# A change to a kernel

A Trainium2 kernel in raw Bass. Each change is traced through the code before it is run; then its result is given, and at the end why.

## The inputs

From the reference program:

~~~python
kernel_name = 'mk_conv_preact_d2_conv_nhwc768_r2_94e408'
~~~

The reference program's inputs, by name, type and shape:

~~~text
x: float32 [4, 32, 32, 384]
L0_conv_in_proj_w: float32 [384, 384]
L0_conv_conv_w: float32 [192, 1, 3, 3]
L0_conv_conv_b: float32 [192]
L0_conv_x_proj_w: float32 [4, 56, 192]
L0_conv_dt_projs_w: float32 [4, 192, 24]
L0_conv_dt_projs_b: float32 [4, 192]
L0_conv_A_logs: float32 [768, 16]
L0_conv_Ds: float32 [768]
L0_conv_out_norm_g: float32 [192]
L0_conv_out_norm_b: float32 [192]
L0_conv_out_proj_w: float32 [384, 192]
L1_conv_w_qkv: float32 [384, 1152]
L1_conv_b_qkv: float32 [1152]
L1_conv_w_proj: float32 [384, 384]
L1_conv_b_proj: float32 [384]
L1_conv_rel_pos_h: float32 [95, 32]
L1_conv_rel_pos_w: float32 [95, 32]
~~~

## The kernel

This version passes the check below. Parts that the changes do not touch are left out, as marked.

~~~python
from contextlib import ExitStack
import concourse.bass as bass
from concourse import mybir
P = 128
B, IMG, C = 4, 32, 384
L = IMG * IMG
CT = C // P
HALF = L // 2
DI, NST, RANK, DIRS = 192, 16, 24, 4
SEQ = DIRS * DI // P
XT = 64
ITEMS = SEQ * NST
NH, HD = 12, 32
HG = P // HD
GROUPS = NH // HG
QB = L // P
STEPS = QB * HG
REL = 2 * IMG - 1
ATT_SCALE = float(HD) ** -0.5
GN_EPS = 1e-5
LN_EPS = 1e-5
SMALL = 2.0 ** -7
DT_AT, EXP_AT, LN_AT, SERIES_AT, SERIES_END_AT, THIRD_AT, PICK_AT, DELTA_AT, DU_AT = 6, 7, 9, 7, 8, 11, 9, 11, 13
C_LAG, ACC_LAG = 3, 5
A_LOG_MAX = 80.0
TILE_ORDER = [0, 3, 1, 4, 2, 5]
F32 = mybir.dt.float32
BF16 = mybir.dt.bfloat16
U8 = mybir.dt.uint8
ALU = mybir.AluOpType
ACT = mybir.ActivationFunctionType
AX_X = mybir.AxisListType.X
KEPT = {
    "group_mean": (3 * P, C), "ident": (P, P), "to_low": (P, P), "to_high": (P, P), "turn": (P, P),
    "chan_mean": (P, P), "head_rows": (NH, C), "rel_h": (P, REL * HG), "rel_w": (P, REL * HG),
}
SCAN_MATS = {"w_in": (3 * P, C), "w_xdbl": (3 * P, 2 * P), "w_dt": (P, SEQ * P)}
ATT_MATS = {"w_qkv": (3 * P, 3 * C), "cos": (P, L), "sin": (P, L)}
TAIL_MATS = {"w_out": (2 * P, C), "w_proj": (3 * P, C)}
COLS = {
    "conv_w": 2 * 9, "conv_b": 2, "dt_b": SEQ, "a_log": SEQ * NST, "skip": 2 * DIRS,
    "norm_g": 2, "norm_b": 2, "b_qkv": 9, "b_proj": 3,
}
class Signal:
    def __init__(self, sem, per_image, unit=1):
        self.sem, self.per_image, self.unit = sem, per_image, unit
    def after(self, b, n):
        return n * self.unit
def build(nc, x, mats, cols, sel_in, onehot, out):
    ctx = ExitStack()
    with ctx:
        def sb(name, shape, dt=F32):
            return ctx.enter_context(nc.sbuf_tensor(name, shape, dt))
        def signal(name, per_image, unit=1):
            return Signal(ctx.enter_context(nc.semaphore(name)), per_image, unit)
        X = sb("residual", [P, CT, L])
        XN = sb("normed", [P, CT, L])
        W = {}
        for name, (rows, width) in (KEPT | TAIL_MATS).items():
            W[name] = sb(name, [min(rows, P), max(rows // P, 1), width])
        COL = {name: sb(name, [P, width]) for name, width in COLS.items()}
        one = sb("one", [P, 1])
        eps = sb("eps", [P, 1])
        a_neg = sb("a_neg", [P, SEQ * NST])
        a_low = sb("a_low", [P, SEQ * NST])
        a_inf = sb("a_inf", [P, SEQ * NST])
        skip_sum = sb("skip_sum", [P, 2])
        bk_scaled = sb("bk_scaled", [P, GROUPS])
        bn = sb("bn", [P, CT, 2, 6])
        mv = sb("mv", [P, CT, 2])
        gs = sb("gs", [P, CT, 2])
        g_tmp = sb("g_tmp", [P, CT])
        g_rstd = sb("g_rstd", [P, CT])
        neg_max = sb("neg_max", [P, 4])
        row_sum = sb("row_sum", [P, QB, NH])
        M0 = -(-max(sum(max(rows // P, 1) * width for rows, width in ATT_MATS.values()),
                    sum(max(rows // P, 1) * width for rows, width in SCAN_MATS.values()) + 3 * NST * P // 2) // HALF)
        arena = sb("arena", [P, M0 * HALF + 34 * L])
        PS = ctx.enter_context(nc.psum_tensor("PS", [P, 8 * HALF], F32))
        def banks(k, n=2):
            return PS[:, k * HALF:(k + n) * HALF]
        PADDED = PS[:, 2 * HALF:2 * HALF + (IMG // 2 + 2) * IMG]
        def place_mats(which, at):
            for name, (rows, width) in which.items():
                k = max(rows // P, 1)
                W[name] = arena[:, at:at + k * width].rearrange("p (k c) -> p k c", k=k)
                at += k * width
            return at
        at = place_mats(SCAN_MATS, 0)
        SEL = arena[0:3 * 2 * NST, at:at + 3 * NST * P // 2].bitcast(BF16).rearrange("p (s c) -> p s c", c=P)
        place_mats(ATT_MATS, 0)
        def from_mats(k, n=1):
            o = M0 * HALF + k * L
            return arena[:, o:o + n * L].rearrange("p (n l) -> p n l", n=n)
        U, YSB, ZS, DTS = from_mats(0, 3), from_mats(3, 3), from_mats(6, 2), from_mats(8)[:, 0, :]
        BCS = from_mats(9, 2).rearrange("p n l -> p (n l)").bitcast(BF16).rearrange("p (g l) -> p g l", g=4)
        DELTA, DU = from_mats(11, 2), from_mats(13, 2)
        SE, SQ3, SR = [from_mats(15 + k)[:, 0, :] for k in range(3)]
        MASK = from_mats(18)[:, 0, 0:L // 4].bitcast(U8)
        R3, R_HC = 3, 4
        HS, DA, BSB, DBU, HC = (from_mats(19, 2), from_mats(21, 3), from_mats(24, R3), from_mats(27, R3),
                                from_mats(30, R_HC))
        CONV = from_mats(19, 2)
        BCP = from_mats(21, 2).rearrange("p n l -> p (n l)").bitcast(BF16)[:, 0:3 * L].rearrange(
            "p (a l) -> p a l", a=3)
        REST = from_mats(23, 2)
        YF, SQ, RSTD = from_mats(11, 2), from_mats(13, 2), from_mats(15)[:, 0, :]
        QX, KX = from_mats(19, HG), from_mats(23, HG)
        V = from_mats(0, 3).rearrange("p n l -> p (n l)").rearrange("p (t c) -> p t c", t=QB)
        OT = from_mats(3, 3)
        PR = from_mats(6, 2)
        QKC = from_mats(8, 3)
        RELC = from_mats(30, 4).rearrange("p (g a) l -> p g a l", g=2)
        PT = from_mats(11, 8).rearrange("p n l -> p (n l)").rearrange("p (s j t q) -> p s j t q", s=2, j=HG, t=QB)
        RAW = [from_mats(k)[:, 0, h * HALF:(h + 1) * HALF] for k in (27, 17) for h in range(2)]
        RT1, RT2 = [from_mats(28 + k)[:, 0, :].rearrange("p (s l) -> p s l", s=2) for k in range(2)]
        OUT = from_mats(27, 3)
        RT = from_mats(10)[:, 0, :]
        columns = signal("columns_loaded", 0, 16)
        consts = signal("consts_loaded", 0, 16)
        prep = signal("consts_prepared", 0)
        a_exp = ctx.enter_context(nc.semaphore("a_exp"))
        image_done = ctx.enter_context(nc.semaphore("image_done"))
        clearing = ctx.enter_context(nc.semaphore("clearing"))
        image_open = ctx.enter_context(nc.semaphore("image_open"))
# ... lines 126 to 130 left out
        out_stored = ctx.enter_context(nc.semaphore("out_stored"))
        conv_input_done = ctx.enter_context(nc.semaphore("conv_input_done"))
# ... lines 133 to 152 left out
        bcs_loaded = signal("bcs_loaded", 12, 16)
        bslot_full = signal("bslot_full", ITEMS + SEQ)
        bslot_free = signal("bslot_free", ITEMS + SEQ)
        cslot_full = signal("cslot_full", ITEMS)
        soft_e = signal("soft_e", SEQ)
# ... lines 158 to 166 left out
        scan_done = signal("scan_done", ITEMS)
        hc_ready = signal("hc_ready", ITEMS)
        acc_done = signal("acc_done", ITEMS)
        y_saved = signal("y_saved", 3)
# ... lines 171 to 208 left out
        def steps(eng, sig, b):
            count = [0]
            def link(ins):
                count[0] += 1
                ins.then_inc(sig.sem, 1)
                eng.wait_ge(sig.sem, sig.after(b, count[0]))
            return link
        per_image = range(x_loaded.sem.num, act_step.sem.num + 1)
        def leave_image(eng, b):
            eng.sem_inc(image_done, 1)
            eng.wait_ge(image_open, b + 1)
        PREPARED = [(0, "q"), (0, "k"), (1, "q"), (2, "q"), (1, "k"), (2, "k")]
        PLACE = {(0, "q"): 0, (0, "k"): 1, (1, "q"): 0, (2, "q"): 2, (1, "k"): 1, (2, "k"): 1}
        JOBS = [[(kind, n) for kind in ("proj", "turn", "rel") for n in range(4)],
# ... lines 223 to 226 left out
        START = [(m, ()) for m in range(5)] + [(5, (0,)), (6, ()), (7, (1,)), (8, (2,)), (9, (3,)), (10, (4,)),
                                               (11, (5,)), (None, (6, 7))]
        JOB_AT = [{2 + m * 7 // 5: m for m in range(len(JOBS[1]))}, {6 + 4 * m: m for m in range(len(JOBS[2]))}, {}]
        ROPE_FOR, REL_FOR = [4, 10, 12], [4, 12, 12]
        def job_bank(phase, m):
            return 7 if phase else 4 + m % 4
        def last_use(n):
            return n - 4 if n < 6 else n - 2
        LATE = [("sums", 0), ("norm", 0, 0), ("norm", 1, 0), ("sums", 1), ("norm", 0, 1), ("norm", 1, 1),
                ("next",), None, None, ("sums", 2), ("norm", 2, 0), ("proj", 0, 0), ("proj", 1, 0), ("proj", 2, 0)]
        LATE_AT = {2 * m + 2: job for m, job in enumerate(LATE) if job}
        def norm_count(g, h):
            return 2 * h + g + 1 if g < 2 else 5 + h
        N_COLUMNS = len(COLS) + 1
        LATER = [name for name in KEPT if name != "group_mean"]
        N_CONST = len(LATER) + len(TAIL_MATS)
        block = ctx.enter_context(nc.Block())
        @block.sync
        def _(sp):
            def load_mats(which, sig):
                for name in which:
                    rows = which[name][0]
                    at = W[name][:, :, :] if name in KEPT or name in TAIL_MATS else W[name]
                    sp.dma_start(at, mats[name].rearrange("(k p) c -> p k c", k=max(rows // P, 1))
                                 ).then_inc(sig.sem, 16)
            def load_scan(i, sig):
                sp.dma_start(XN[:, :, :], x[bass.ds(i, 1), :, :].rearrange("o (k p) l -> p (o k) l", p=P)
                             ).then_inc(sig.sem, 16)
                load_mats(SCAN_MATS, sig)
                sp.dma_start(SEL, sel_in).then_inc(sig.sem, 16)
# ... lines 257 to 265 left out
            with sp.Fori(0, B) as b:
# ... lines 267 to 269 left out
                for part, ready in enumerate((bc_hi, bc_mid, bc_split)):
                    sp.wait_ge(ready.sem, ready.after(b, 1))
                    for g in range(4):
                        sp.dma_start(BCS[32 * part:32 * part + 32, g, :], BCP[32 * g:32 * g + 32, part, :]
                                     ).then_inc(bcs_loaded.sem, 16)
                sp.wait_ge(acc_done.sem, acc_done.after(b, ITEMS))
                load_mats(ATT_MATS, att_loaded)
                for j in range(HG):
                    sp.dma_start(KX[HD:3 * HD, j, :], onehot).then_inc(onehot_loaded.sem, 16)
                def operands(g, j):
                    rows = slice(HD * j, HD * j + HD)
                    return [(QX[0:HD, j, :], QKC[rows, PLACE[g, "q"], :]),
                            (KX[0:HD, j, :], QKC[rows, PLACE[g, "k"], :]),
                            (QX[HD:2 * HD, j, :], RELC[j::HG, g // 2, 0, :]),
                            (QX[2 * HD:3 * HD, j, :], RELC[j::HG, g // 2, 1, :])]
# ... lines 285 to 308 left out
        def _(pe):
            pe.wait_ge(columns.sem, 16 * N_COLUMNS)
            def half_product(dst, h, pairs):
                for k, (lhs, rhs) in enumerate(pairs):
                    last = pe.matmul(dst, lhs, rhs(h), start=(k == 0), stop=(k == len(pairs) - 1))
                return last
            def product(dst, pairs):
                for h in range(2):
                    for k, (lhs, rhs) in enumerate(pairs):
                        last = pe.matmul(dst[:, h * HALF:(h + 1) * HALF], lhs, rhs(h),
                                         start=(k == 0), stop=(k == len(pairs) - 1))
                return last
            def flat(ap):
                return lambda h: ap[:, h * HALF:(h + 1) * HALF]
            def turned(ap):
                return lambda h: ap.rearrange("p (w h) -> p h w", h=IMG)[:, h * (IMG // 2):(h + 1) * (IMG // 2), :]
            def group_stats(ready, done, n, bank):
                pe.wait_ge(ready.sem, n)
                for m in range(CT):
                    near = [k for k in range(CT) if abs(k - m) <= 1]
                    for k in near:
                        last = pe.matmul(PS[:, bank * HALF + 2 * m:bank * HALF + 2 * m + 2],
                                         W["group_mean"][:, k, m * P:(m + 1) * P], mv[:, k, :],
                                         start=(k == near[0]), stop=(k == near[-1]), skip_group_check=True)
                last.then_inc(done.sem, 1)
            group_stats(first_gn[0], first_gn[1], 1, 7)
            pe.wait_ge(xn_first.sem, 1)
            pe.wait_ge(first_mats.sem, first_mats.after(0, len(SCAN_MATS) + 1))
            xn = [flat(XN[:, k, :]) for k in range(CT)]
            def conv_input():
                product(banks(4), [(W["w_in"][:, k, 0:P], xn[k]) for k in range(CT)]).then_inc(conv_input_done, 1)
            conv_input()
            with pe.Fori(0, B) as b:
                pe.wait_ge(pads_zero.sem, pads_zero.after(b, 1))
                for part, row, first_row, n_rows in ((0, 1, 0, 15), (0, 16, 15, 2), (1, 0, 15, 16), (1, 16, 31, 1)):
                    for k in range(CT):
                        last = pe.matmul(PADDED[XT * part:XT * part + XT, row * IMG:(row + n_rows) * IMG],
                                         W["w_in"][:, k, P:DI], XN[:, k, first_row * IMG:(first_row + n_rows) * IMG],
                                         start=(k == 0), stop=(k == CT - 1), skip_group_check=True)
                last.then_inc(xh_psum.sem, 1)
                for c0, rows, bank in ((DI, P, 0), (DI + P, XT, 6)):
                    last = product(banks(bank)[0:rows, :],
                                   [(W["w_in"][:, k, c0:c0 + rows], xn[k]) for k in range(CT)])
                last.then_inc(z_psum.sem, 1)
                def x_proj(which, k):
                    for h in range(2):
                        last = pe.matmul(banks(4 + 2 * which + h, 1), W["w_xdbl"][:, k, which * P:(which + 1) * P],
                                         U[:, k, h * HALF:(h + 1) * HALF], start=(k == 0), stop=(k == 2),
                                         skip_group_check=True)
                    return last
                slot = [0]
                def b_slot():
                    if slot[0]:
                        pe.wait_ge(bslot_free.sem, bslot_free.after(b, slot[0]))
                    slot[0] += 1
                def dt_product(s):
                    b_slot()
                    t = TILE_ORDER[s]
                    product(banks(0), [(W["w_dt"][:, 0, t * P:(t + 1) * P], flat(DTS))]
                            ).then_inc(bslot_full.sem, 1)
                def broadcast(dst, i, c):
                    s, n = divmod(i, NST)
                    t = TILE_ORDER[s]
                    return product(dst, [(SEL[:, (t % 3) * NST + n, :], flat(BCS[0:96, 2 * (t // 3) + c, :]))])
                def c_product(i):
                    if i >= 2:
                        pe.wait_ge(hc_ready.sem, hc_ready.after(b, i - 1))
                    broadcast(banks(2 + 2 * (i % 2)), i, 1).then_inc(cslot_full.sem, 1)
                def accumulate(i):
                    pe.wait_ge(hc_ready.sem, hc_ready.after(b, i + 1))
                    pair, k = divmod(i, 2 * NST)
                    if k == 0 and pair:
                        pe.wait_ge(y_saved.sem, y_saved.after(b, pair))
                    for h in range(2):
                        last = pe.matmul(banks(6)[:, h * HALF:(h + 1) * HALF], W["ident"][:, 0, :],
                                         HC[:, i % R_HC, h * HALF:(h + 1) * HALF],
                                         start=(k == 0), stop=(k == 2 * NST - 1), skip_group_check=True)
                    last.then_inc(acc_done.sem, 1)
                pe.wait_ge(z_read.sem, z_read.after(b, 1))
                pe.wait_ge(u_ready.sem, u_ready.after(b, 1))
                x_proj(0, 0)
                x_proj(1, 0)
                pe.wait_ge(u_ready.sem, u_ready.after(b, 2))
                x_proj(0, 1)
                x_proj(0, 2).then_inc(xdbl_psum.sem, 1)
                x_proj(1, 1)
# ... lines 395 to 398 left out
                pe.wait_ge(bcs_loaded.sem, bcs_loaded.after(b, 12))
                for i in range(ITEMS):
                    s, n = divmod(i, NST)
                    b_slot()
                    broadcast(banks(0), i, 0).then_inc(bslot_full.sem, 1)
                    if n == DT_AT and s < SEQ - 1:
                        dt_product(s + 1)
                    if i >= C_LAG:
                        c_product(i - C_LAG)
                    if i >= ACC_LAG:
                        accumulate(i - ACC_LAG)
                def bank(k, h):
                    return banks(2 * k + h, 1)
                low, high, idn = W["to_low"][:, 0, :], W["to_high"][:, 0, :], W["ident"][:, 0, :]
                def add_sums(dst, h, lhs, rhs, start=False, stop=False):
                    return pe.matmul(dst, lhs, rhs(h), start=start, stop=stop, skip_group_check=True)
                for i in range(ITEMS, ITEMS + ACC_LAG):
                    if i - C_LAG < ITEMS:
                        c_product(i - C_LAG)
                    accumulate(i - ACC_LAG)
                    if i == ITEMS:
                        pe.wait_ge(bslot_free.sem, bslot_free.after(b, ITEMS + SEQ))
                        for h in range(2):
                            add_sums(bank(0, h), h, idn, flat(YSB[:, 0, :]), start=True)
                    elif i == ITEMS + 1:
                        for h in range(2):
                            add_sums(bank(0, h), h, low, turned(YSB[:, 1, :]))
                    elif i == ITEMS + 2:
                        pe.wait_ge(hc_ready.sem, hc_ready.after(b, ITEMS - 1))
                        for h in range(2):
                            add_sums(bank(1, h)[0:XT, :], h, idn[:, 0:XT], flat(YSB[:, 1, :]), start=True)
                pe.wait_ge(y_saved.sem, y_saved.after(b, 3))
                for h in range(2):
                    add_sums(bank(0, h), h, high, turned(YSB[:, 2, :]), stop=True)
                    add_sums(bank(1, h)[0:XT, :], h, low[:, 0:XT], turned(YSB[:, 2, :]), stop=True
                             ).then_inc(y_psum.sem, 1)
                cm = W["chan_mean"][:, 0, :]
                for h in range(2):
                    pe.wait_ge(yf_ready.sem, yf_ready.after(b, h + 1))
                    half_product(bank(2, h), h, [(cm, flat(YF[:, 0, :])), (cm[0:XT, :], flat(YF[0:XT, 1, :]))]
                                 ).then_inc(mean_psum.sem, 1)
                for h in range(2):
                    pe.wait_ge(sq_ready.sem, sq_ready.after(b, h + 1))
                    half_product(bank(3, h), h, [(cm, flat(SQ[:, 0, :])), (cm[0:XT, :], flat(SQ[0:XT, 1, :]))]
                                 ).then_inc(var_psum.sem, 1)
                for h in range(2):
                    pe.wait_ge(yg_ready.sem, yg_ready.after(b, h + 1))
                    for m in range(CT):
                        last = half_product(bank(m, h), h, [
                            (W["w_out"][:, 0, m * P:(m + 1) * P], flat(YF[:, 0, :])),
                            (W["w_out"][0:XT, 1, m * P:(m + 1) * P], flat(YF[0:XT, 1, :]))])
                        last.then_inc(op_psum.sem, 1)
                group_stats(gn_stats, gn_psum, 1, 6)
                pe.wait_ge(xn_ready.sem, xn_ready.after(b, 1))
                pe.wait_ge(att_loaded.sem, att_loaded.after(b, len(ATT_MATS)))
                def value_product(t, k):
                    if t >= 4 and k == 0:
                        pe.wait_ge(v_saved.sem, v_saved.after(b, t - 3))
                    last = pe.matmul(banks(t % 4, 1)[:, 0:C], XN[:, k, t * P:(t + 1) * P],
                                     W["w_qkv"][:, k, 2 * C:3 * C], start=(k == 0), stop=(k == CT - 1))
                    if k == CT - 1:
                        last.then_inc(v_psum.sem, 1)
                job_saved = {"proj": raw_saved, "turn": sin_done, "rel": rel_saved}
                def job(phase, m, blocks=()):
                    kind, n = JOBS[phase][m]
                    between = [(t, k) for t in blocks for k in range(CT)]
                    if phase or m >= 4:
                        before, k = JOBS[0][m - 4] if phase == 0 else \
                            JOBS[phase][m - 1] if m else JOBS[phase - 1][-1]
                        pe.wait_ge(job_saved[before].sem, job_saved[before].after(b, k + 1))
                    dst = banks(job_bank(phase, m), 1)
                    if kind == "proj":
                        tensor, h = divmod(n, 2)
                        g, side = PREPARED[tensor]
                        c0 = "qk".index(side) * C + g * P
                        if n == 1:
                            pe.wait_ge(xn_ready.sem, xn_ready.after(b, 2))
                        half_product(dst, h, [(W["w_qkv"][:, k, c0:c0 + P], xn[k]) for k in range(CT)]
                                     ).then_inc(proj_psum.sem, 1)
                    elif kind == "turn":
                        pe.wait_ge(raw_saved.sem, raw_saved.after(b, n + 1))
                        pe.matmul(dst, W["turn"][:, 0, :], RAW[n if n < 4 else n % 2], start=True, stop=True
                                  ).then_inc(turn_psum.sem, 1)
                    else:
# ... lines 483 to 498 left out
                def scores(s):
                    g, k = divmod(s, STEPS)
                    qb, j = divmod(k, HG)
                    if qb == 0:
                        pe.wait_ge(head_loaded[j].sem, head_loaded[j].after(b, 4 * (g + 1)))
                    if s >= 2:
                        pe.wait_ge(exp_done.sem, exp_done.after(b, s - 1))
                    product(banks(2 * (s % 2)), [(QX[0:3 * HD, j, qb * P:(qb + 1) * P], flat(KX[0:3 * HD, j, :]))]
                            ).then_inc(s_psum.sem, 1)
                def turn_probs(s):
                    pe.wait_ge(exp_done.sem, exp_done.after(b, s + 1))
                    if s:
                        pe.wait_ge(pt_saved.sem, pt_saved.after(b, s))
                    for t in range(QB):
                        last = pe.transpose(banks(4)[:, t * P:(t + 1) * P], PR[:, s % 2, t * P:(t + 1) * P], idn)
                    last.then_inc(pt_psum.sem, 1)
                def weigh(n):
                    g = n // QB
                    pe.wait_ge(pt_saved.sem, pt_saved.after(b, HG * (n + 1)))
                    if n:
                        pe.wait_ge(o_saved.sem, o_saved.after(b, n))
                    for t in range(QB):
                        for j in range(HG):
                            head = HG * g + j
                            last = pe.matmul(banks(6, 1)[HD * j:HD * j + HD, (n % 2) * P:(n % 2 + 1) * P],
                                             V[:, t, head * HD:(head + 1) * HD], PT[:, n % 2, j, t, :],
                                             start=(t == 0), stop=(t == QB - 1), skip_group_check=True)
                    last.then_inc(o_psum.sem, 1)
                def late(job):
# ... lines 528 to 543 left out
                    elif job[0] == "norm":
# ... lines 545 to 549 left out
                        pe.matmul(banks(7, 1), W["head_rows"][0:rows, 0, at:at + P],
                                  RT[0:rows, h * HALF:(h + 1) * HALF],
                                  start=True, stop=True).then_inc(rb_psum.sem, 1)
                    elif job[0] == "next":
                        pe.wait_ge(on_ready.sem, on_ready.after(b, 4))
# ... lines 555 to 562 left out
                def project(m, ks):
                    for k in ks:
                        last = pe.matmul(banks(m, 1), W["w_proj"][:, k, m * P:(m + 1) * P], OT[:, k, HALF:L],
                                         start=(k == 0), stop=(k == CT - 1), skip_group_check=True)
                    return last
# ... lines 568 to 602 left out
        def _(dve):
# ... lines 604 to 609 left out
            dve.tensor_reduce(skip_sum[:, :], sk, AX_X, ALU.add).then_inc(prep.sem, 1)
            dve.tensor_scalar(bk_scaled[:, :], COL["b_qkv"][:, 3:6], ATT_SCALE, None, ALU.mult).then_inc(prep.sem, 1)
            dve.wait_ge(prep.sem, 4)
            dve.wait_ge(first_x.sem, first_x.after(0, 1))
            def half_stats(src, h):
                for k in range(CT):
                    last = dve.bn_stats(bn[:, k, h, :], src[:, k, h * HALF:(h + 1) * HALF])
                return last
            def group_moments(link, stats):
                for k in range(CT):
                    last = dve.bn_aggr(mv[:, k, :], bn[:, k, :, :])
                link(last)
                link(dve.tensor_tensor(g_tmp[:, :], mv[:, :, 0], mv[:, :, 0], ALU.mult))
                dve.tensor_tensor(mv[:, :, 1], mv[:, :, 1], g_tmp[:, :], ALU.add).then_inc(stats.sem, 1)
            def group_variance(link, psum, var, n, bank):
                dve.wait_ge(psum.sem, n)
                link(dve.tensor_copy(gs[:, :, :], PS[:, bank * HALF:bank * HALF + 2 * CT].rearrange(
                    "p (m t) -> p m t", t=2)))
                link(dve.tensor_tensor(g_tmp[:, :], gs[:, :, 0], gs[:, :, 0], ALU.mult))
                link(dve.tensor_tensor(g_tmp[:, :], gs[:, :, 1], g_tmp[:, :], ALU.subtract))
                dve.tensor_scalar(g_tmp[:, :], g_tmp[:, :], GN_EPS, None, ALU.add).then_inc(var.sem, 1)
            def normalise(rstd, n, src, at=slice(0, L)):
                dve.wait_ge(rstd.sem, n)
                for k in range(CT):
                    last = dve.tensor_scalar(XN[:, k, at], src[:, k, at], gs[:, k, 0:1], g_rstd[:, k:k + 1],
                                             ALU.subtract, ALU.mult)
                return last
# ... lines 637 to 642 left out
            with dve.Fori(0, B) as b:
                link = steps(dve, dve_step, b)
                dve.memset(PADDED[0:XT, 0:IMG], 0.0)
                dve.memset(PADDED[XT:P, (IMG // 2 + 1) * IMG:(IMG // 2 + 2) * IMG], 0.0).then_inc(pads_zero.sem, 1)
                grid = banks(4).rearrange("p (h w) -> p h w", h=IMG)
                padded = PADDED.rearrange("p (h w) -> p h w", w=IMG)
                wc = COL["conv_w"]
                for m, src, rows in ((0, grid, IMG), (1, padded, IMG // 2)):
# ... lines 651 to 655 left out
                    for tap in [0, 1, 2, 3, 5, 6, 7, 8]:
# ... lines 657 to 662 left out
                        last = dve.scalar_tensor_tensor(
                            out=dst, in0=src[:, y0 + dy + m:y1 + dy + m, x0 + dx:x1 + dx],
                            scalar=wc[:, 9 * m + tap:9 * m + tap + 1], in1=dst, op0=ALU.mult, op1=ALU.add)
                    last.then_inc(conv_done.sem, 1)
                dve.wait_ge(bc_hi.sem, bc_hi.after(b, 1))
# ... lines 668 to 672 left out
                def soft_series(s):
                    dve.wait_ge(soft_e.sem, soft_e.after(b, s + 1))
                    dve.tensor_scalar(MASK, SE, SMALL, None, ALU.is_lt)
                    dve.scalar_tensor_tensor(out=SQ3, in0=SE, scalar=-1.5, in1=SE, op0=ALU.add,
                                             op1=ALU.mult).then_inc(soft_q2.sem, 1)
                def soft_series_end(s):
                    dve.wait_ge(soft_q2.sem, soft_q2.after(b, s + 1))
                    dve.scalar_tensor_tensor(out=SQ3, in0=SQ3, scalar=3.0, in1=SE, op0=ALU.add,
                                             op1=ALU.mult).then_inc(soft_q.sem, 1)
                def soft_pick(s):
                    dve.wait_ge(soft_ln.sem, soft_ln.after(b, s + 1))
                    dve.wait_ge(soft_q3.sem, soft_q3.after(b, s + 1))
                    dve.copy_predicated(DELTA[:, s % 2, :], MASK, SQ3).then_inc(soft_log.sem, 1)
                def scan(i):
                    s = i // NST
                    dve.wait_ge(da_ready.sem, da_ready.after(b, i + 1))
                    dve.wait_ge(dbu_ready.sem, dbu_ready.after(b, i + 1))
                    if i >= 2:
                        dve.wait_ge(hc_ready.sem, hc_ready.after(b, i - 1))
                    step = 1 if TILE_ORDER[s] < 3 else -1
                    dve.tensor_tensor_scan(HS[:, i % 2, ::step], DA[:, i % 3, ::step], DBU[:, i % R3, ::step],
                                           0.0, ALU.mult, ALU.add).then_inc(scan_done.sem, 1)
                def times_c(i):
                    dve.wait_ge(scan_done.sem, scan_done.after(b, i + 1))
                    dve.wait_ge(cslot_full.sem, cslot_full.after(b, i + 1))
                    if i >= R_HC:
                        dve.wait_ge(acc_done.sem, acc_done.after(b, i - R_HC + 1))
                    dve.tensor_tensor(HC[:, i % R_HC, :], HS[:, i % 2, :], banks(2 + 2 * (i % 2)), ALU.mult
                                      ).then_inc(hc_ready.sem, 1)
                soft_series(0)
                soft_series_end(0)
                dve.wait_ge(soft_q.sem, soft_q.after(b, 1))
                dve.tensor_scalar(SQ3, SQ3, 1.0 / 3.0, None, ALU.mult).then_inc(soft_q3.sem, 1)
                soft_pick(0)
                dve.wait_ge(soft_log.sem, soft_log.after(b, 1))
                dve.tensor_tensor(DELTA[:, 0, :], DELTA[:, 0, :], SR, ALU.add).then_inc(delta_ready.sem, 1)
                dve.wait_ge(delta_ready.sem, delta_ready.after(b, 1))
                dve.tensor_tensor(DU[:, 0, :], DELTA[:, 0, :], U[:, TILE_ORDER[0] % 3, :], ALU.mult
                                  ).then_inc(du_ready.sem, 1)
                dve.wait_ge(du_ready.sem, du_ready.after(b, 1))
                dve.wait_ge(bslot_free.sem, bslot_free.after(b, 1 + dt_before(0)))
                dve.tensor_tensor(DBU[:, 0, :], DU[:, 0, :], BSB[:, 0, :], ALU.mult).then_inc(dbu_ready.sem, 1)
                for i in range(ITEMS):
                    s, n = divmod(i, NST)
                    scan(i)
                    if i:
                        times_c(i - 1)
                    if s < SEQ - 1 and n == SERIES_AT:
                        soft_series(s + 1)
                    if s < SEQ - 1 and n == SERIES_END_AT:
                        soft_series_end(s + 1)
                    if s < SEQ - 1 and n == PICK_AT:
                        soft_pick(s + 1)
                times_c(ITEMS - 1)
                def half(h):
                    return slice(h * HALF, (h + 1) * HALF)
                def bank(k, h):
                    return banks(2 * k + h, 1)
                for h in range(2):
                    dve.wait_ge(y_psum.sem, y_psum.after(b, h + 1))
                    for m, rows in ((0, P), (1, XT)):
                        last = dve.scalar_tensor_tensor(out=YF[0:rows, m, half(h)], in0=U[0:rows, m, half(h)],
                                                        scalar=skip_sum[0:rows, m:m + 1], in1=bank(m, h)[0:rows, :],
                                                        op0=ALU.mult, op1=ALU.add)
                    last.then_inc(yf_ready.sem, 1)
                for h in range(2):
                    dve.wait_ge(yf_ready.sem, yf_ready.after(b, h + 1))
                    dve.wait_ge(mean_psum.sem, mean_psum.after(b, h + 1))
                    for m, rows in ((0, P), (1, XT)):
                        last = dve.tensor_tensor(YF[0:rows, m, half(h)], YF[0:rows, m, half(h)], bank(2, h)[0:rows, :],
                                                 ALU.subtract)
                    last.then_inc(yc_ready.sem, 1)
                for h in range(2):
                    dve.wait_ge(rstd_ready.sem, rstd_ready.after(b, h + 1))
                    for m, rows in ((0, P), (1, XT)):
                        last = dve.scalar_tensor_tensor(
                            out=YF[0:rows, m, half(h)], in0=YF[0:rows, m, half(h)],
                            scalar=COL["norm_g"][0:rows, m:m + 1],
                            in1=RSTD[0:rows, half(h)], op0=ALU.mult, op1=ALU.mult)
                    link(last)
                    for m, rows in ((0, P), (1, XT)):
                        last = dve.scalar_tensor_tensor(
                            out=YF[0:rows, m, half(h)], in0=YF[0:rows, m, half(h)],
# ... lines 756 to 803 left out
                def save_turned(s):
                    n = s // HG
                    dve.wait_ge(pt_psum.sem, pt_psum.after(b, s + 1))
                    if n >= 2:
                        dve.wait_ge(o_psum.sem, o_psum.after(b, n - 1))
                    dve.tensor_copy(PT[:, n % 2, s % HG, :, :], banks(4).rearrange("p (t q) -> p t q", t=QB)
                                    ).then_inc(pt_saved.sem, 1)
# ... lines 811 to 834 left out
                def invert_sums(which):
                    last_step = (2 * STEPS, 2 * STEPS + STEPS // 2, 3 * STEPS)[which]
                    rows = row_sum[:, :, 0:2 * HG] if which == 0 else \
                        row_sum[:, (which - 1) * QB // 2:which * QB // 2, 2 * HG:3 * HG]
                    dve.wait_ge(exp_done.sem, exp_done.after(b, last_step))
                    dve.reciprocal(rows, rows).then_inc(rs_ready.sem, 1)
                for m in range(len(JOBS[0])):
                    job(0, m)
                for s in range(STEPS * GROUPS):
# ... lines 844 to 847 left out
                    dve.tensor_reduce(neg_max[:, s % 4:s % 4 + 1], banks(2 * (s % 2)), AX_X, ALU.max,
                                      negate=True).then_inc(max_done.sem, 1)
                    if k - 1 in JOB_AT[g]:
                        job(g + 1, JOB_AT[g][k - 1])
# ... lines 852 to 873 left out
        def _(act):
            act.wait_ge(columns.sem, 16 * N_COLUMNS)
            act.wait_ge(prep.sem, 1)
            act.activation(a_neg[:, :], a_low[:, :], ACT.Exp).then_inc(a_exp, 1)
            act.wait_ge(a_exp, 1)
            act.mul(a_neg[:, :], a_neg[:, :], -1.0).then_inc(prep.sem, 1)
# ... lines 880 to 883 left out
            act.wait_ge(a_exp, 2)
            act.activation(g_rstd[:, :], g_rstd[:, :], ACT.Exp, scale=-0.5).then_inc(first_gn[3].sem, 1)
            with act.Fori(0, B) as b:
                link = steps(act, act_step, b)
                def by_column(ap):
                    return ap.rearrange("p (h w) -> p w h", h=IMG)
                def grid(ap):
                    return ap.rearrange("p (w h) -> p w h", h=IMG)
                for m, src in ((0, banks(4)), (1, PADDED[:, IMG:(IMG // 2 + 1) * IMG])):
                    if m == 0:
                        act.wait_ge(conv_input_done, b + 1)
                    else:
                        act.wait_ge(xh_psum.sem, xh_psum.after(b, 1))
                    act.activation(CONV[:, m, 0:src.shape[1]], src, ACT.Identity, bias=COL["conv_b"][:, m:m + 1],
                                   scale=COL["conv_w"][:, 9 * m + 4:9 * m + 5]).then_inc(centre_done.sem, 1)
                act.wait_ge(conv_done.sem, conv_done.after(b, 1))
                act.activation(U[:, 0, :], CONV[:, 0, :], ACT.Silu).then_inc(u_ready.sem, 1)
                act.wait_ge(z_psum.sem, z_psum.after(b, 1))
                act.activation(ZS[:, 0, :], banks(0), ACT.Silu)
                act.activation(ZS[0:XT, 1, :], banks(6)[0:XT, :], ACT.Silu).then_inc(z_read.sem, 1)
                act.activation(grid(U[XT:P, 1, :]), by_column(CONV[0:XT, 0, :]), ACT.Silu)
                act.activation(grid(U[0:XT, 2, :]), by_column(CONV[XT:P, 0, :]), ACT.Silu)
                act.wait_ge(conv_done.sem, conv_done.after(b, 2))
                for h in range(2):
                    src = CONV[XT * h:XT * h + XT, 1, 0:HALF]
                    act.activation(U[0:XT, 1, h * HALF:(h + 1) * HALF], src, ACT.Silu)
                    last = act.activation(grid(U[XT:P, 2, :])[:, :, h * (IMG // 2):(h + 1) * (IMG // 2)],
                                          src.rearrange("p (h w) -> p w h", w=IMG), ACT.Silu)
                last.then_inc(u_ready.sem, 1)
                act.preload_act_table_set("natural_log_exp_and_others")
                act.wait_ge(xdbl_psum.sem, xdbl_psum.after(b, 1))
                act.activation(DTS, banks(4), ACT.Copy).then_inc(dts_saved.sem, 1)
                slot = [0]
                def soft(s):
                    t = TILE_ORDER[s]
                    slot[0] += 1
                    act.wait_ge(bslot_full.sem, bslot_full.after(b, slot[0]))
                    bias = COL["dt_b"][:, t:t + 1]
                    if s:
                        act.wait_ge(delta_ready.sem, delta_ready.after(b, s))
                    link(act.activation(SE, banks(0), ACT.Abs, bias=bias))
                    act.activation(SR, banks(0), ACT.Relu, bias=bias).then_inc(bslot_free.sem, 1)
                def soft_exp(s):
                    act.activation(SE, SE, ACT.Exp, scale=-1.0).then_inc(soft_e.sem, 1)
                def soft_log1p(s):
                    act.wait_ge(soft_e.sem, soft_e.after(b, s + 1))
                    act.activation(DELTA[:, s % 2, :], SE, ACT.Ln, bias=one[:, 0:1]).then_inc(soft_ln.sem, 1)
                def soft_third(s):
                    act.wait_ge(soft_q.sem, soft_q.after(b, s + 1))
                    act.activation(SQ3, SQ3, ACT.Copy, scale=1.0 / 3.0).then_inc(soft_q3.sem, 1)
                def decay(i):
                    s, n = divmod(i, NST)
                    if n == 0:
                        act.wait_ge(delta_ready.sem, delta_ready.after(b, s + 1))
                    if i >= 3:
                        act.wait_ge(scan_done.sem, scan_done.after(b, i - 2))
                    at = TILE_ORDER[s] * NST + n
                    act.activation(DA[:, i % 3, :], DELTA[:, s % 2, :], ACT.Exp, bias=a_inf[:, at:at + 1],
                                   scale=a_neg[:, at:at + 1]).then_inc(da_ready.sem, 1)
                act.wait_ge(xdbl_psum.sem, xdbl_psum.after(b, 2))
                act.activation(BCP[:, 0, :], banks(6), ACT.Copy).then_inc(bc_hi.sem, 1)
                soft(0)
                soft_exp(0)
                soft_log1p(0)
                for i in range(ITEMS):
                    s, n = divmod(i, NST)
                    slot[0] += 1
                    act.wait_ge(bslot_full.sem, bslot_full.after(b, slot[0]))
                    if i >= R3:
                        act.wait_ge(dbu_ready.sem, dbu_ready.after(b, i - R3 + 1))
                    act.activation(BSB[:, i % R3, :], banks(0), ACT.Copy).then_inc(bslot_free.sem, 1)
                    decay(i)
                    if n == DT_AT and s < SEQ - 1:
                        soft(s + 1)
                    if n == EXP_AT and s < SEQ - 1:
                        soft_exp(s + 1)
                    if n == LN_AT and s < SEQ - 1:
                        soft_log1p(s + 1)
                    if n == THIRD_AT and s < SEQ - 1:
                        soft_third(s + 1)
                    pair, k = divmod(i, 2 * NST)
                    if (k == ACC_LAG - 1 and pair) or i == ITEMS - 1:
                        done = pair if i != ITEMS - 1 else pair + 1
                        act.wait_ge(acc_done.sem, acc_done.after(b, 2 * NST * done))
                        act.activation(YSB[:, done - 1, :], banks(6), ACT.Copy).then_inc(y_saved.sem, 1)
                def half(h):
                    return slice(h * HALF, (h + 1) * HALF)
                for h in range(2):
                    act.wait_ge(yc_ready.sem, yc_ready.after(b, h + 1))
                    act.activation(SQ[:, 0, half(h)], YF[:, 0, half(h)], ACT.Square)
                    act.activation(SQ[0:XT, 1, half(h)], YF[0:XT, 1, half(h)], ACT.Square).then_inc(sq_ready.sem, 1)
                for h in range(2):
                    act.wait_ge(var_psum.sem, var_psum.after(b, h + 1))
                    link(act.activation(RSTD[:, half(h)], banks(6 + h, 1), ACT.Ln, bias=eps[:, 0:1]))
                    act.activation(RSTD[:, half(h)], RSTD[:, half(h)], ACT.Exp, scale=-0.5).then_inc(rstd_ready.sem, 1)
                def group_rstd(n):
                    act.wait_ge(gn_var.sem, gn_var.after(b, n))
                    link(act.activation(g_rstd[:, :], g_tmp[:, :], ACT.Ln))
                    act.activation(g_rstd[:, :], g_rstd[:, :], ACT.Exp, scale=-0.5).then_inc(gn_rstd.sem, 1)
                group_rstd(1)
                def save_v(t):
                    act.wait_ge(v_psum.sem, v_psum.after(b, t + 1))
                    act.activation(V[:, t, :], banks(t % 4, 1)[:, 0:C], ACT.Copy).then_inc(v_saved.sem, 1)
                def job(phase, m):
                    kind, n = JOBS[phase][m]
                    if kind != "proj":
                        return
                    act.wait_ge(proj_psum.sem, proj_psum.after(b, n + 1))
                    if n >= 4:
                        act.wait_ge(turn_psum.sem, turn_psum.after(b, last_use(n) + 1))
                        act.wait_ge(cos_done.sem, cos_done.after(b, last_use(n) + 1))
                    g, side = PREPARED[n // 2]
                    bias = COL["b_qkv"][:, g:g + 1] if side == "q" else bk_scaled[:, g:g + 1]
                    act.activation(RAW[n if n < 4 else n % 2], banks(job_bank(phase, m), 1), ACT.Identity, bias=bias,
                                   scale=1.0 if side == "q" else ATT_SCALE).then_inc(raw_saved.sem, 1)
                def save_turned(s):
                    n = s // HG
                    act.wait_ge(pt_psum.sem, pt_psum.after(b, s + 1))
                    if n >= 2:
                        act.wait_ge(o_psum.sem, o_psum.after(b, n - 1))
                    act.activation(PT[:, n % 2, s % HG, :, :], banks(4).rearrange("p (t q) -> p t q", t=QB),
                                   ACT.Copy).then_inc(pt_saved.sem, 1)
                def save_sums(n):
                    g, qb = divmod(n, QB)
                    act.wait_ge(o_psum.sem, o_psum.after(b, n + 1))
                    act.activation(OT[:, g, qb * P:(qb + 1) * P], banks(6, 1)[:, (n % 2) * P:(n % 2 + 1) * P],
                                   ACT.Copy).then_inc(o_saved.sem, 1)
                for m, blocks in START:
                    if m is not None:
# ... lines 1013 to 1015 left out
                for s in range(STEPS * GROUPS):
                    g, k = divmod(s, STEPS)
                    qb, j = divmod(k, HG)
                    act.wait_ge(max_done.sem, max_done.after(b, s + 1))
                    if s >= 2:
                        act.wait_ge(pt_psum.sem, pt_psum.after(b, s - 1))
                    at = HG * g + j
                    act.activation(PR[:, s % 2, :], banks(2 * (s % 2)), ACT.Exp, bias=neg_max[:, s % 4:s % 4 + 1],
                                   accum_out=row_sum[:, qb, at:at + 1]).then_inc(exp_done.sem, 1)
                    if k - 1 in JOB_AT[g]:
                        job(g + 1, JOB_AT[g][k - 1])
# ... lines 1027 to 1036 left out
        def _(pool):
            with pool.Fori(0, B) as b:
                def delta(s):
                    pool.wait_ge(soft_log.sem, soft_log.after(b, s + 1))
                    pool.tensor_tensor(DELTA[:, s % 2, :], DELTA[:, s % 2, :], SR, ALU.add
                                       ).then_inc(delta_ready.sem, 1)
                def times_u(s):
                    pool.wait_ge(delta_ready.sem, delta_ready.after(b, s + 1))
                    pool.tensor_tensor(DU[:, s % 2, :], DELTA[:, s % 2, :], U[:, TILE_ORDER[s] % 3, :], ALU.mult
                                       ).then_inc(du_ready.sem, 1)
                pool.wait_ge(dbu_ready.sem, dbu_ready.after(b, 1))
                for i in range(1, ITEMS):
# ... lines 1049 to 1052 left out
                    if i >= R3:
                        pool.wait_ge(scan_done.sem, scan_done.after(b, i - R3 + 1))
                    pool.tensor_tensor(DBU[:, i % R3, :], DU[:, s % 2, :], BSB[:, i % R3, :], ALU.mult
                                       ).then_inc(dbu_ready.sem, 1)
# ... lines 1057 to 1075 left out
def dt_before(i):
    s, n = divmod(i, NST)
    return 1 + s + (1 if n > DT_AT and s < SEQ - 1 else 0)
def kernel(x, L0_conv_in_proj_w, L0_conv_conv_w, L0_conv_conv_b, L0_conv_x_proj_w, L0_conv_dt_projs_w,
# ... lines 1080 to 1087 left out
    def halves(v, twice=False):
        v = np.asarray(v)
        o = np.zeros((P, 2) + v.shape[1:], f)
        o[:, 0] = v[:P]
        o[:XT, 1] = v[P:]
        if twice:
            o[XT:, 1] = v[P:]
        return o
    def tiles(v):
        return np.ascontiguousarray(np.asarray(v).reshape(-1, P).T)
# ... lines 1098 to 1164 left out
    def given(name, a, dtype=f):
        a = np.ascontiguousarray(a, dtype)
        arrays[name] = a
        return nc.dram_tensor(name, a.shape, mybir.dt.from_np(a.dtype), kind="ExternalInput").ap()
# ... lines 1169 to 1173 left out
    out_ap = nc.dram_tensor("out_t", (B, C, L), F32, kind="ExternalOutput").ap()
# ... lines 1175 to 1179 left out
~~~

## The check

Each version is built for the chip and then run in the instruction-level simulator with its race detector on. The run must end, and the outputs must be finite and agree with the reference within bounds. A version can fail by a data race, a semaphore race, a deadlock, NaN or inf, wrong values, a read of memory that it has not written, or a refusal by the build. The simulator fills memory that was never written with NaN and refuses most reads of bytes that still belong to an earlier tile.

## Change 1, to the kernel above

~~~diff
--- before.py
+++ after.py
@@ -20,7 +20,8 @@
 GN_EPS = 1e-5
 LN_EPS = 1e-5
 SMALL = 2.0 ** -7
-DT_AT, EXP_AT, LN_AT, SERIES_AT, SERIES_END_AT, THIRD_AT, PICK_AT, DELTA_AT, DU_AT = 6, 7, 9, 7, 8, 11, 9, 11, 13
+DT_AT, EXP_AT, LN_AT, SERIES_AT, SERIES_END_AT, THIRD_AT, PICK_AT, DELTA_AT, DU_AT = 6, 5, 7, 6, 7, 9, 10, 12, 14
+B_AHEAD = 2
 C_LAG, ACC_LAG = 3, 5
 A_LOG_MAX = 80.0
 TILE_ORDER = [0, 3, 1, 4, 2, 5]
@@ -79,6 +80,7 @@
         PS = ctx.enter_context(nc.psum_tensor("PS", [P, 8 * HALF], F32))
         def banks(k, n=2):
             return PS[:, k * HALF:(k + n) * HALF]
+        C_PSUM, DA = banks(2), banks(4)
         PADDED = PS[:, 2 * HALF:2 * HALF + (IMG // 2 + 2) * IMG]
         def place_mats(which, at):
             for name, (rows, width) in which.items():
@@ -98,8 +100,7 @@
         SE, SQ3, SR = [from_mats(15 + k)[:, 0, :] for k in range(3)]
         MASK = from_mats(18)[:, 0, 0:L // 4].bitcast(U8)
         R3, R_HC = 3, 4
-        HS, DA, BSB, DBU, HC = (from_mats(19, 2), from_mats(21, 3), from_mats(24, R3), from_mats(27, R3),
-                                from_mats(30, R_HC))
+        HS, BSB, DBU, HC = from_mats(19, 2), from_mats(24, R3), from_mats(27, R3), from_mats(30, R_HC)
         CONV = from_mats(19, 2)
         BCP = from_mats(21, 2).rearrange("p n l -> p (n l)").bitcast(BF16)[:, 0:3 * L].rearrange(
             "p (a l) -> p a l", a=3)
@@ -371,9 +372,9 @@
                     t = TILE_ORDER[s]
                     return product(dst, [(SEL[:, (t % 3) * NST + n, :], flat(BCS[0:96, 2 * (t // 3) + c, :]))])
                 def c_product(i):
-                    if i >= 2:
-                        pe.wait_ge(hc_ready.sem, hc_ready.after(b, i - 1))
-                    broadcast(banks(2 + 2 * (i % 2)), i, 1).then_inc(cslot_full.sem, 1)
+                    if i >= 1:
+                        pe.wait_ge(hc_ready.sem, hc_ready.after(b, i))
+                    broadcast(C_PSUM, i, 1).then_inc(cslot_full.sem, 1)
                 def accumulate(i):
                     pe.wait_ge(hc_ready.sem, hc_ready.after(b, i + 1))
                     pair, k = divmod(i, 2 * NST)
@@ -423,10 +424,9 @@
                     elif i == ITEMS + 1:
                         for h in range(2):
                             add_sums(bank(0, h), h, low, turned(YSB[:, 1, :]))
-                    elif i == ITEMS + 2:
-                        pe.wait_ge(hc_ready.sem, hc_ready.after(b, ITEMS - 1))
-                        for h in range(2):
-                            add_sums(bank(1, h)[0:XT, :], h, idn[:, 0:XT], flat(YSB[:, 1, :]), start=True)
+                pe.wait_ge(hc_ready.sem, hc_ready.after(b, ITEMS))
+                for h in range(2):
+                    add_sums(bank(1, h)[0:XT, :], h, idn[:, 0:XT], flat(YSB[:, 1, :]), start=True)
                 pe.wait_ge(y_saved.sem, y_saved.after(b, 3))
                 for h in range(2):
                     add_sums(bank(0, h), h, high, turned(YSB[:, 2, :]), stop=True)
@@ -690,14 +690,14 @@
                     if i >= 2:
                         dve.wait_ge(hc_ready.sem, hc_ready.after(b, i - 1))
                     step = 1 if TILE_ORDER[s] < 3 else -1
-                    dve.tensor_tensor_scan(HS[:, i % 2, ::step], DA[:, i % 3, ::step], DBU[:, i % R3, ::step],
+                    dve.tensor_tensor_scan(HS[:, i % 2, ::step], DA[:, ::step], DBU[:, i % R3, ::step],
                                            0.0, ALU.mult, ALU.add).then_inc(scan_done.sem, 1)
                 def times_c(i):
                     dve.wait_ge(scan_done.sem, scan_done.after(b, i + 1))
                     dve.wait_ge(cslot_full.sem, cslot_full.after(b, i + 1))
                     if i >= R_HC:
                         dve.wait_ge(acc_done.sem, acc_done.after(b, i - R_HC + 1))
-                    dve.tensor_tensor(HC[:, i % R_HC, :], HS[:, i % 2, :], banks(2 + 2 * (i % 2)), ALU.mult
+                    dve.tensor_tensor(HC[:, i % R_HC, :], HS[:, i % 2, :], C_PSUM, ALU.mult
                                       ).then_inc(hc_ready.sem, 1)
                 soft_series(0)
                 soft_series_end(0)
@@ -935,37 +935,43 @@
                     s, n = divmod(i, NST)
                     if n == 0:
                         act.wait_ge(delta_ready.sem, delta_ready.after(b, s + 1))
-                    if i >= 3:
-                        act.wait_ge(scan_done.sem, scan_done.after(b, i - 2))
+                    if i >= 1:
+                        act.wait_ge(scan_done.sem, scan_done.after(b, i))
                     at = TILE_ORDER[s] * NST + n
-                    act.activation(DA[:, i % 3, :], DELTA[:, s % 2, :], ACT.Exp, bias=a_inf[:, at:at + 1],
+                    act.activation(DA, DELTA[:, s % 2, :], ACT.Exp, bias=a_inf[:, at:at + 1],
                                    scale=a_neg[:, at:at + 1]).then_inc(da_ready.sem, 1)
                 act.wait_ge(xdbl_psum.sem, xdbl_psum.after(b, 2))
                 act.activation(BCP[:, 0, :], banks(6), ACT.Copy).then_inc(bc_hi.sem, 1)
-                soft(0)
-                soft_exp(0)
-                soft_log1p(0)
-                for i in range(ITEMS):
+                def take_b(i):
                     s, n = divmod(i, NST)
                     slot[0] += 1
                     act.wait_ge(bslot_full.sem, bslot_full.after(b, slot[0]))
                     if i >= R3:
                         act.wait_ge(dbu_ready.sem, dbu_ready.after(b, i - R3 + 1))
                     act.activation(BSB[:, i % R3, :], banks(0), ACT.Copy).then_inc(bslot_free.sem, 1)
-                    decay(i)
                     if n == DT_AT and s < SEQ - 1:
                         soft(s + 1)
+                soft(0)
+                soft_exp(0)
+                soft_log1p(0)
+                for i in range(B_AHEAD):
+                    take_b(i)
+                for i in range(ITEMS):
+                    s, n = divmod(i, NST)
+                    decay(i)
+                    pair, k = divmod(i, 2 * NST)
+                    if (k == ACC_LAG - 1 and pair) or i == ITEMS - 1:
+                        done = pair if i != ITEMS - 1 else pair + 1
+                        act.wait_ge(acc_done.sem, acc_done.after(b, 2 * NST * done))
+                        act.activation(YSB[:, done - 1, :], banks(6), ACT.Copy).then_inc(y_saved.sem, 1)
+                    if i + B_AHEAD < ITEMS:
+                        take_b(i + B_AHEAD)
                     if n == EXP_AT and s < SEQ - 1:
                         soft_exp(s + 1)
                     if n == LN_AT and s < SEQ - 1:
                         soft_log1p(s + 1)
                     if n == THIRD_AT and s < SEQ - 1:
                         soft_third(s + 1)
-                    pair, k = divmod(i, 2 * NST)
-                    if (k == ACC_LAG - 1 and pair) or i == ITEMS - 1:
-                        done = pair if i != ITEMS - 1 else pair + 1
-                        act.wait_ge(acc_done.sem, acc_done.after(b, 2 * NST * done))
-                        act.activation(YSB[:, done - 1, :], banks(6), ACT.Copy).then_inc(y_saved.sem, 1)
                 def half(h):
                     return slice(h * HALF, (h + 1) * HALF)
                 for h in range(2):
~~~

### Trace

1. The hunks, in order.
 - Constants: EXP/LN/SERIES/SERIES_END/THIRD/PICK/DELTA/DU become 5, 7, 6, 7, 9, 10, 12, 14; DT_AT stays 6; `B_AHEAD = 2`.
 - `C_PSUM, DA = banks(2), banks(4)`: one C slot in banks 2-3, one decay slot in banks 4-5.
 - The arena `DA` at 21..23 goes; HS 19, BSB 24, DBU 27 and HC 30 stay.
 - `c_product` waits `hc_ready` i instead of i-1 and writes `C_PSUM`.
 - The `bank(1, h)` start sums move behind the tail loop, with `hc_ready` ITEMS.
 - `scan` and `times_c` read the new operands.
 - ACT: `decay` waits `scan_done` i; `take_b` runs two items ahead and holds `soft(s + 1)`; the YSB save moves before it.

2. Operand legality. ACT writes `DA` as fp32 in PSUM, [128, 1024], two 2 KiB banks. The Trainium skill lets ScalarE write PSUM in 4-byte dtypes. The scan has `DA[:, ::step]` in PSUM and DBU in SBUF; `times_c` has HS in SBUF and `C_PSUM`. Each has one PSUM tensor input, and the skill's limit for VectorE is one. Pool, which cannot touch PSUM, uses only DELTA, DU, BSB, DBU, U and SR in its printed lines. Shapes match: 1024 columns on every side, and step -1 reverses the whole range as before. Legal.

3. Does `DA` meet another user of banks 4-5? Before the scan, `x_proj(0, k)` writes 4-5 and ACT reads them into DTS. `decay(0)` comes after that copy on ACT and also waits `delta_ready` 1, which depends through `dt_product(0)` on DTS. The convolution's reads of `banks(4)` precede `u_ready`, hence `x_proj`. Accumulation stays in banks 6-7 and B in 0-1. After the scan, the mean product writes `bank(2, h)` = 4, 5 behind `yf_ready`, which DVE issues after scan 95 and `times_c(95)`. The range is free in between.

4. Is one `DA` slot safe? `decay(0)` has no earlier scan. `decay(1)` waits `scan_done` 1, so scan 0 has ended. `decay(40)` waits 40, so scan 39 has ended; `decay(95)` waits 95. The scan itself waits `da_ready` i+1. Write and read alternate, so neither bytes nor bank collide.

5. Is one C slot safe? `c_product(1)` waits `hc_ready` 1, posted by `times_c(0)`; `c_product(50)` waits 50; `c_product(95)` waits 95. `times_c(i)` waits `cslot_full` i+1. PE and DVE alternate on banks 2-3 while ACT works in 4-5. The first C write meets PADDED, whose readers finished before `u_ready`. Closed.

6. Can the tighter C chain stop PE? In trip i PE runs B(i), then C(i-3) waiting for `times_c(i-4)`, then accumulate(i-5). `times_c(i-4)` needs C(i-4) from PE trip i-1, scan i-3 ahead of it on DVE, and for i-4 >= 4 accumulate(i-8) from trip i-3. Scan i-3 needs `decay(i-3)`, which stands behind `take_b(i-2)` on ACT, and so B(i-2) from an earlier PE trip. No wait points forward.

7. Does running B ahead close a cycle? ACT order is B0, B1, decay 0, B2, decay 1, B3. At trip 20 `take_b(22)` needs B(22) and `dbu_ready` 20, which is DBU 19. Pool needs scan 17 for the slot of DBU 20, and scan 16 for DBU 19. PE trip 22 needs B(21) freed at ACT trip 19, C(18) from trip 21, and within that trip only `hc_ready` 18. `times_c(19)` on DVE trip 20 needs C(19) from PE trip 22, whose `b_slot` needs `take_b(21)` from ACT trip 19. That is already done by `decay(20)`. BSB reuse is held by `dbu_ready` i-2: item i-3 has been multiplied. No cycle.

8. Slot counts. PE fills dt(0), B0..B6, dt(1), B7. ACT's counter takes soft(0) = 1, B0 = 2, B6 = 8, then `soft(1)` inside `take_b(6)` = 9, B7 = 10. DVE's first DBU waits `1 + dt_before(0)` = 2, which is B0. `dt_before(7)` = 2 gives 10 for B7. Order and counts agree; the total remains 102.

9. The softplus steps. `soft(s + 1)` now runs in ACT trip n = 4 (item n+2 = 6), exp in 5, Ln in 7, third in 9. DVE runs series in 6, its end in 7, pick in 10. Is any wait circular? Series at DVE trip 6 needs ACT trip 5, whose `decay(5)` needs scan 4 and whose `take_b(7)` needs PE trip 7. PE trip 6 needs `hc_ready` 3 and trip 7 `hc_ready` 4, both earlier. Third at ACT trip 9 needs `soft_q` from DVE trip 7. Pick at DVE trip 10 needs ACT trip 9; that trip's `take_b(11)` needs PE trip 10 with `hc_ready` 7. Order holds.

10. Buffers of that chain. SE and SR are rewritten only after `delta_ready` s+1, so pick and Pool's add are past. The Ln of s+1 overwrites the DELTA half of s-1, whose decays ended and whose DU fed scans already awaited. Exp reads SE after the `link` wait on Abs. Pool's delta and times_u move to 12 and 14, after pick at 10; their call sites are partly left out. `times_u` waits `delta_ready` s+1 and `delta` waits `soft_log`, both printed.

11. The YSB save. At ACT trip 36 it waits `acc_done` 32, accumulate(31) in PE trip 36. PE reaches that with B(36), freed slots up to B(35) (ACT trip 33), and `hc_ready` 33. Only afterwards does ACT call `take_b(38)`. PE trip 37 issues B(37) before accumulate(32) waits `y_saved` 1, so `take_b(37)` at ACT trip 35 is not blocked. Had the save followed `take_b(38)`, PE trip 38 would stand behind `y_saved` and a cycle would appear; the printed order avoids it. At trip 95 all B items are already taken, and accumulate(95) needs nothing more from ACT.

12. Tail sums. C(93), C(94), C(95) are issued in trips 96, 97, 98. The moved `bank(1, h)` start writes banks 2-3 after `hc_ready` 96, so `times_c(95)` has read `C_PSUM`. YSB[1] is saved: accumulate(64) waited `y_saved` 2. Each half is its own bank, one start, then the stop after `y_saved` 3. The bit clearing touches only a finished C product.

13. Arena. BSB[0] at 24 overlaps REST[1]; `take_b(0)` needs B0, behind `bcs_loaded` 12, behind `bc_split`. Nothing takes over rows 21..23 in the scan.

14. Weighing. No fault was found on the printed lines. The riskiest new access is ACT's overwrite of the single PSUM `DA`, closed by `act.wait_ge(scan_done.sem, scan_done.after(b, i))`. The largest remaining doubt is the left-out Pool lines and the build's acceptance of the reversed PSUM scan operand. The forecast is a pass.

Verdict before the run: it passes the check (chance of passing: 88 in 100).

### Result

The version passed the check. It also gave the right result on a Trainium2 chip.

## Why change 1 passed

A near version deadlocked:

~~~text
DeadlockException: Deadlock detected!
simulate(): machine quiescent with 40 timeline(s) still parked — deadlock:
  core 0 I-109: parked on SemWait { wait: SyncWait { sync_type: semaphore, id: 153, ant_name: Some("acc_done"), wait_mode: sem_ge_imm, wait_value: Some(96), wait_reg: None }, receive_overhead_ns: 0 }
  core 0 I-4030: parked on SemWait { wait: SyncWait { sync_type: semaphore, id: 140, ant_name: Some("cslot_full"), wait_mode: sem_ge_imm, wait_value: Some(36), wait_reg: None }, receive_overhead_ns: 11 }
[cut]
~~~

From that version to this one:

~~~diff
--- before.py
+++ after.py
@@ -960,4 +960,9 @@
                     s, n = divmod(i, NST)
                     decay(i)
+                    pair, k = divmod(i, 2 * NST)
+                    if (k == ACC_LAG - 1 and pair) or i == ITEMS - 1:
+                        done = pair if i != ITEMS - 1 else pair + 1
+                        act.wait_ge(acc_done.sem, acc_done.after(b, 2 * NST * done))
+                        act.activation(YSB[:, done - 1, :], banks(6), ACT.Copy).then_inc(y_saved.sem, 1)
                     if i + B_AHEAD < ITEMS:
                         take_b(i + B_AHEAD)
@@ -968,9 +973,4 @@
                     if n == THIRD_AT and s < SEQ - 1:
                         soft_third(s + 1)
-                    pair, k = divmod(i, 2 * NST)
-                    if (k == ACC_LAG - 1 and pair) or i == ITEMS - 1:
-                        done = pair if i != ITEMS - 1 else pair + 1
-                        act.wait_ge(acc_done.sem, acc_done.after(b, 2 * NST * done))
-                        act.activation(YSB[:, done - 1, :], banks(6), ACT.Copy).then_inc(y_saved.sem, 1)
                 def half(h):
                     return slice(h * HALF, (h + 1) * HALF)
~~~

The easiest place to break is ACT's order once it takes B two items ahead. PE's `accumulate(32)`, in trip 37, has k == 0 and pair 1, so it waits `y_saved` 1. That signal comes only from ACT's save, in ACT trip 36. In this version the save stands between `decay(i)` and `take_b(i + B_AHEAD)`. Its wait, `acc_done` 32, is met by `accumulate(31)` at the end of PE trip 36, which needs nothing behind the save.

The near version saved after `take_b(i + B_AHEAD)`. At ACT trip 36 that call is `take_b(38)`, which waits for B(38). PE issues B(38) at the head of trip 38, behind `accumulate(32)`. So ACT waits for PE and PE for ACT's save.

The message fits: the wait on `cslot_full` 36 is likely DVE's `times_c(35)`, since `c_product(35)` belongs to PE trip 38 while trip 37 issued only `c_product(34)`. The `acc_done` 96 wait is likely the sync engine's. The printed part does not name the ACT and PE waits. The rule, that a consumer must not wait for work queued behind its own signal before it has sent that signal, comes from the code.

The single DA and C slots are held by `scan_done` i and `hc_ready` i.

The trace in hindsight. The forecast was right. Step 11 decided it, and predicted the near version's cycle through `take_b(38)` and `y_saved`.

Step 7 is false where it says of PE trip 22 "whose b_slot needs take_b(21) from ACT trip 19. That is already done by decay(20)". Item 22 has n = 6, so `dt_product(2)` calls `b_slot` again before C(19). It needs `take_b(22)`, in ACT trip 20 after `decay(20)`, which waits `dbu_ready` 20, the DBU 19 that needs scan 16. No cycle follows, so the conclusion stands.

Step 10's call sites for `delta` and `times_u` were left out. The result settles the build's acceptance of the reversed PSUM scan operand and those left-out Pool lines for the check; the chip result is right as well.

To carry over. When a consumer is moved to take items ahead of its loop, check each save in the same loop that the producer waits on: it must come before the take whose item the producer issues only after that save.
